# A change to a kernel

A Trainium2 kernel in raw Bass. Each change is traced through the code before it is run; then its result is given, and at the end why.

## The inputs

The reference program's inputs, by name, type and shape:

~~~text
L0_attn_inputs: float32 [1, 2048, 1024]
L0_attn_conv_w: float32 [3, 1024, 768]
L0_attn_conv_b: float32 [768]
L0_attn_wq: float32 [256, 16, 64]
L0_attn_bq: float32 [16, 64]
L0_attn_wk: float32 [256, 16, 64]
L0_attn_bk: float32 [16, 64]
L0_attn_wv: float32 [256, 16, 64]
L0_attn_bv: float32 [16, 64]
L0_attn_wo: float32 [16, 64, 256]
L0_attn_bo: float32 [256]
L0_attn_proj_w: float32 [256, 1024]
L0_attn_proj_b: float32 [1024]
L0_ffn_weight: float32 [1024, 1024]
L0_ffn_bias: float32 [1024]
L0_ffn_gate_w: float32 [8, 1024]
L0_ffn_in_channel_scale: float32 [8, 1024]
L0_ffn_out_channel_scale: float32 [8, 1024]
~~~

## The kernel

This version passes the check below. Parts that the changes do not touch are left out, as marked.

~~~python
from collections import namedtuple
from contextlib import ExitStack
import concourse.bass as bass
from concourse import mybir
F32 = mybir.dt.float32
F32R = mybir.dt.float32r
ALU = mybir.AluOpType
ACT = mybir.ActivationFunctionType
AX = mybir.AxisListType
P = 128
T = 2048
D = 1024
KD = D // P
E = 8
QROWS = 32
W = 256
WC = W // P
NCH = 3 * WC
TAPS = 3
H = 16
# ... lines 21 to 26 left out
HALF = 512
FTOK = 256
FT = FTOK // P
NG = T // FTOK
PIECES = [[], [0], [1], [2, 3]]
def wait(eng, sem, value):
    if not isinstance(value, int) or value > 0:
        eng.wait_ge(sem, value)
# ... lines 35 to 37 left out
def first_round(g):
    return isinstance(g, int) and g == 0
def early(g):
    return isinstance(g, int) and g < 2
def late(g):
# ... lines 43 to 49 stand in the diff
VectorSteps = namedtuple("VectorSteps", "start constants tile_stats mean_var stats normalise_tile normalise round_scales part_scales "
                                        "softmax scale low last_stats last_normalise differences body")
ScalarSteps = namedtuple("ScalarSteps", "copy_t sign_w copy_logits exponent copy_routing high copy_normed body")
TensorSteps = namedtuple("TensorSteps", "transposes logits logits_back routing in_scale normed body")
def feed_forward(nc, sems, set_up, turn, src, dst, w_t, bias, gate_t, ics, ocs, ident, X, conv, sb, banks):
# ... lines 55 to 63 stand in the diff
    l_full, l_copied, lt_full = sem("l_full"), sem("l_copied"), sem("lt_full")
# ... lines 65 to 71 left out
    y_stored = [sem(f"y_stored{p}") for p in range(2)]
# ... lines 73 to 79 left out
    wv = w_t.rearrange("(s k p) o -> s p k o", k=2, p=P)
# ... lines 81 to 88 left out
    ics3 = sb("ics3", [P, D], F32R)
    ocs3 = sb("ocs3", [P, D], F32R)
    hbias = sb("hbias", [P, D])
    gateT = sb("gateT", [P, (KD - 1) * E + QROWS])
    logT = sb("logT", [P, FTOK])
    four_to_one = sb("four_to_one", [P, E])
    rt4 = sb("rt4", [P, FT, P])
    rT = sb("rT", [P, 2, FTOK], F32R)
# ... lines 97 to 112 left out
        scale_rows = sb("ics_raw", [P, D])[:], sb("ocs_raw", [P, D])[:]
        rounded = sb("ics_hi", [P, D], F32R), sb("ocs_hi", [P, D], F32R)
# ... lines 115 to 177 left out
    def pool(pool):
# ... lines 179 to 199 left out
        def differences(g):
            quads = bass.ds(g * (FTOK // 4) + 1, FTOK // 4)
# ... lines 202 to 229 left out
    def vector(dve):
# ... lines 231 to 311 left out
        def low(g, p, k):
# ... lines 313 to 355 left out
        def differences(copied, first, count):
            quads = slice(first + 1, first + 1 + count)
# ... lines 358 to 399 left out
    def scalar(act):
        def copy_t(g, p, q):
            act.wait_ge(t_full, 4 * g + q + 1)
            wait(act, scaled, 8 * g - 16 + 2 * q + 2)
            bank = p_n if early(g) and q % 2 else p_t
            act.copy(xT[p][:, 2 * q:2 * q + 2, :], bank[:].rearrange("p (k t) -> p k t", k=2)).then_inc(t_copied, 1)
        def copy_logits(g):
            act.wait_ge(l_full, g + 1)
            act.copy(logT[:], p_r[:, 0:FTOK]).then_inc(l_copied, 1)
# ... lines 409 to 411 left out
        def copy_routing(g, p):
            act.wait_ge(r_full, g + 1)
            act.copy(rT[:, p, :], p_r[:, 0:FTOK]).then_inc(r_copied, 1)
        def high(g, p, k):
            act.wait_ge(scaled, 8 * g + k + 1)
# ... lines 417 to 423 stand in the diff
            k0 = c % 2 * 4
            bank = p_t if late(g) and c % 2 else p_n
            quads = bass.ds(g * (FTOK // 4) + (c // 2 * 32 + 1), 32)
            act.copy(Xp[:, k0:k0 + 4, :, quads], bank[:].rearrange("p (k s m) -> p k s m", k=4, s=4)).then_inc(n_copied, 1)
        def body(g, p):
            for q in range(4):
                act.wait_ge(o_full, 4 * g + q + 1)
                wait(act, m_scaled, 4 * g + q - 1)
# ... lines 432 to 570 left out
def first_phase(nc, sems, set_up, x, x1, w_t, bias, gate_t, ics, ocs, ident, X, conv):
    with ExitStack() as ctx:
        def sb(name, shape, dt=F32):
            if name == "w_raw":
                return nc.alloc_sbuf_tensor_at("f1_w_raw", shape, dt, offset=conv.at)
            return ctx.enter_context(nc.sbuf_tensor(f"f1_{name}", shape, dt))
        def ps(name, shape):
            return ctx.enter_context(nc.psum_tensor(f"f1_{name}", shape, F32))
        banks = tuple(ps(name, [P, HALF]) for name in ("p_t", "p_n", "p_r", "p_o")) + (ps("p_s", [P, 2, HALF]), ps("p_m", [P, 2, HALF]))
        first = feed_forward(nc, sems, set_up, 0, x, x1, w_t, bias, gate_t, ics, ocs, ident, X, conv, sb, banks)
# ... lines 581 to 683 left out
QUADS4 = T // 4
ROW = QUADS4 + 2
# ... lines 686 to 698 stand in the diff
            size = 4
            for n in shape[1:]:
                size *= n
            if offset is None:
                offset = self.end
                self.end += -(-size // 32) * 32
            return nc.alloc_sbuf_tensor_at(f"c_{name}", shape, dt, offset=offset)
        self.at = self.end = at
        self.vh = sb("vh", [P, 2, KD, QUADS4], F32R)
        self.vf = sb("vf", [P, 2, KD, QUADS4], F32, self.end)
# ... lines 709 to 737 stand in the diff
        j, c, h = n // (2 * NCH), n // 2 % NCH, n % 2
# ... lines 739 to 743 left out
        sp.dma_start(self.raw[:, h, taps, :], self.conv_w[c, h, :, taps, :]).then_inc(self.raw_loaded[h], 16)
# ... lines 745 to 755 left out
    def first_filter(self, dve, n, f):
        i, h = 2 * n + f, n % 2
        dve.wait_ge(self.outer_made, n + 1)
        if i >= RING:
# ... lines 760 to 766 stand in the diff
    shifted, plane_step = sem("shifted"), sem("plane_step")
# ... lines 768 to 774 stand in the diff
    vh, vf, vl, ring_f, ring, room, raw, Y = conv.vh, conv.vf, conv.vl, conv.ring_f, conv.ring, conv.room, conv.raw, conv.Y
    cb, ncb, used = conv.cb, conv.ncb, conv.used
    with ExitStack() as ctx:
        p_m = ctx.enter_context(nc.psum_tensor("c_p_m", [P, 2, 2, QUADS4], F32))
        p_u = ctx.enter_context(nc.psum_tensor("c_p_u", [P, 4, QUADS4], F32))
# ... lines 780 to 782 left out
        def plane(k, s, first=1):
# ... lines 784 to 787 left out
        def _(sp):
            sp.dma_start(cb[:], conv_b).then_inc(bias_loaded, 16)
            for n in range(2, PAIRS):
                conv.load(sp, n)
                if n == 4 * NCH + 3:
# ... lines 793 to 809 stand in the diff
                wait(pool, plane_step, 7 * k - 5)
                pool.tensor_tensor(room[:, 0], plane(k, 3, 0), plane(k, 1, 0), ALU.add).then_inc(shifted, 1)
                wait(pool, plane_step, 7 * k - 3)
                pool.tensor_tensor(room[:, 1], plane(k, 0, 2), plane(k, 0), ALU.subtract).then_inc(shifted, 1)
# ... lines 814 to 821 left out
        def _(act):
            def high(n, f):
                i, h = 2 * n + f, n % 2
                if n < 4 * NCH:
                    act.wait_ge(sum_made, i - 4 * NCH + 1)
                    source = p_u[:, 2 * h + f, :]
                else:
                    act.wait_ge(raw_loaded[h], 16 * (n // 2) + 16)
                    source = raw[:, h, 2 * f, :]
# ... lines 831 to 893 left out
            for n in range(4 * NCH + 2, PAIRS):
                for f in range(2):
                    high(n, f)
                if n % 2 and n >= 4 * NCH + 5:
# ... lines 898 to 903 stand in the diff
                w, r = plane(k, 3), plane(k, 2)
                dve.scalar_tensor_tensor(vf[:, 0, k, :], r, 2.0, w, ALU.mult, ALU.add).then_inc(data_ready, 1)
                dve.scalar_tensor_tensor(vf[:, 1, k, :], r, -2.0, w, ALU.mult, ALU.add).then_inc(data_ready, 1)
            def planes(k):
                done = 7 * k
                p0, p1, r, w = (plane(k, s) for s in range(4))
                dve.wait_ge(shifted, 2 * k + 2)
                wait(dve, plane_step, done)
                dve.scalar_tensor_tensor(p_u[:, 0, :], p1, -3.0, w, ALU.mult, ALU.add).then_inc(plane_step, 1)
                dve.scalar_tensor_tensor(p_u[:, 1, :], room[:, 0], 4.0, w, ALU.mult, ALU.add).then_inc(plane_step, 1)
                dve.scalar_tensor_tensor(p0, p0, -3.0, r, ALU.mult, ALU.add).then_inc(plane_step, 1)
                dve.scalar_tensor_tensor(r, r, -5.0, room[:, 1], ALU.mult, ALU.add).then_inc(plane_step, 1)
                dve.wait_ge(plane_step, done + 2)
                dve.scalar_tensor_tensor(p1, p1, -4.0, p_u[:, 1, :], ALU.mult, ALU.add).then_inc(plane_step, 1)
                dve.wait_ge(plane_step, done + 3)
                dve.tensor_tensor(w, p_u[:, 0, :], p0, ALU.subtract).then_inc(plane_step, 1)
                dve.tensor_tensor(p0, p_u[:, 0, :], p0, ALU.add).then_inc(plane_step, 1)
# ... lines 921 to 929 left out
            def finish(n, f):
# ... lines 931 to 933 left out
                else:
                    dve.wait_ge(filter_high, i - 4 * NCH + 1)
                    source = p_u[:, 2 * h + f, :] if n < 4 * NCH else raw[:, h, 2 * f, :]
# ... lines 937 to 1000 left out
            for n in range(4 * NCH, PAIRS):
# ... lines 1002 to 1011 left out
                if n % 2 and n >= 4 * NCH + 5:
                    m = (n - 4 * NCH - 5) // 2
# ... lines 1014 to 1019 stand in the diff
            conv.first_split_low(dve, NCH - 1)
        @block.tensor
        def _(pe):
            def bank_taken(n, f):
                if n < 2:
                    return
                if f == 0:
                    pe.wait_ge(first_taken, n - 1)
                elif n - 2 < NCH:
                    pe.wait_ge(second_taken, n - 1)
                elif n - 2 < 2 * NCH:
                    pe.wait_ge(first_taken, n - 1)
                else:
                    pe.wait_ge(y_final, n - 2 - 2 * NCH + 1)
            def product(n, h, f, q):
                j, c = n // NCH, n % NCH
                i, k = 4 * n + 2 * h + f, KQ * h + q
                slot, cols = i % RING, slice(q * P, q * P + P)
# ... lines 1038 to 1062 left out
GT = 4
GTOK = GT * P
AG = T // GTOK
QUADS = H // 4
# ... lines 1067 to 1071 left out
def general(first, last):
# ... lines 1073 to 1075 left out
    if not first:
        for n, u in enumerate((1, 3, 5, 7, 9, 11, 12, 13)):
            rounds[u].append(("proj", -1, n))
    after = [("wo", 0, m) for m in range(WC)]
# ... lines 1080 to 1091 stand in the diff
def number(g, first, last, step):
# ... lines 1093 to 1107 stand in the diff
    s_full, s_masked, s_max, s_bias, exp_done = sem("s_full"), sem("s_masked"), sem("s_max"), sem("s_bias"), sem("exp_done")
# ... lines 1109 to 1111 left out
    oo_hi, oo_lo = sem("oo_hi"), sem("oo_lo")
    x_loaded, x_biased, x_summed, x_stored = ([sem(f"{n}{t}") for t in range(GT)] for n in ("x_loaded", "x_biased", "x_summed", "x_stored"))
    x1v = x1.rearrange("(g t p) d -> g t p d", p=P, t=GT)
    x2v = x2.rearrange("(g t p) d -> g t p d", p=P, t=GT)
    with ExitStack() as ctx:
        def sb(name, shape, offset, dt=F32):
            return nc.alloc_sbuf_tensor_at(f"a_{name}", shape, dt, offset=conv.at + offset)
        def ps(name, shape):
            return ctx.enter_context(nc.psum_tensor(f"a_{name}", shape, F32))
        hi, lo = {}, {}
        for n, name in enumerate(WEIGHTS):
# ... lines 1123 to 1135 stand in the diff
        sums = sb("sums", [P, SLOTS, 4], 94272)
        start_cells = sb("start_cells", [P, 2], 94336)
        wp_raw = sb("wp_raw", [P, WC, D], 96256)
        lo["wp"] = sb("wp_lo", [P, WC, D], 96256, F32R)
        hi["wp"] = sb("wp_hi", [P, WC, D], 104448, F32R)
# ... lines 1141 to 1148 left out
        def second_sb(name, shape, dt=F32):
# ... lines 1150 to 1153 left out
            else:
# ... lines 1155 to 1157 left out
                small_at[0] += -(-size // 32) * 32
# ... lines 1159 to 1167 stand in the diff
        def parts(tensors):
            (lh, ll), (rh, rl) = tensors
            return ((lh, rh), (lh, rl), (ll, rh))
        def groups(eng, body):
            body(0, True, False)
            with eng.Fori(1, AG - 1) as g:
                body(g, False, False)
            body(AG - 1, False, True)
# ... lines 1176 to 1184 stand in the diff
                    sp.wait_ge(x_stored[n], 16 * before + 1)
                sp.dma_start(room, x1v[g, t]).then_inc(x_loaded[n], 16)
            def store_x(g, t):
                n, room, before = place(g, t)
                sp.wait_ge(x_summed[n], 2 * before + 2)
# ... lines 1190 to 1201 stand in the diff
                    for n in range(2):
                        sp.wait_ge(x_stored[n], 2 * 16 + 1)
                    s2.load_x(0, 0)
# ... lines 1205 to 1213 stand in the diff
                    store_x(g - 1, 0)
                    load_x(g - 1, 2)
# ... lines 1216 to 1229 stand in the diff
                s2.load_w(n)
            load_x(AG - 1, 0)
            load_x(AG - 1, 1)
            sp.wait_ge(pv_done, UNITS * AG)
# ... lines 1234 to 1236 left out
            sp.wait_ge(gen_full, number(AG - 1, False, True, ("wo", 0, WC - 1)) + 1)
# ... lines 1238 to 1250 left out
        def _(pool):
            s2 = second.pool(pool)
            pool.wait_ge(conv.first_taken, NCH)
            for a in range(4):
                rows = slice(32 * a, 32 * a + 32)
                wait(pool, mask_made, 3 * a)
                pool.memset(order[:], 0.0).then_inc(mask_made, 1)
                pool.wait_ge(mask_made, 3 * a + 1)
                pool.affine_select(out=order[:].rearrange("p (s m) -> p s m", s=4), in_=order[:].rearrange("p (s m) -> p s m", s=4),
                                   compare_op=ALU.is_ge, fill=MASKED, base=-(P - 1) * a,
                                   pattern=[[-1, 4], [-4, P // 4]], channel_multiplier=4).then_inc(mask_made, 1)
# ... lines 1262 to 1275 stand in the diff
                    add_bias(g - 1, 1)
                for u in range(UNITS):
                    pool.wait_ge(sum_inverted, UNITS * g + u + 1)
                    r = u % SLOTS
                    pool.tensor_tensor(s[:, r], s[:, r], sums[:, r].unsqueeze(2).broadcast_to([P, 4, P]),
# ... lines 1281 to 1286 stand in the diff
                    if last and u == 8:
                        s2.power(1)
                if last:
                    pool.wait_ge(s_full, UNITS * AG)
                    s2.zero_routing()
            groups(pool, body)
            for t in range(GT):
                add_bias(AG - 1, t)
            s2.power(2)
            s2.halve_bias()
            group_loop(pool, s2.body)
# ... lines 1298 to 1306 stand in the diff
                if what == "qk" and i % 2 == 0:
                    act.wait_ge(gen_full, count)
                    wait(act, s_full, UNITS * (g + offset) + 4 * (i // 4) - 4)
                    c = i // 2
                    act.activation(q[:, c // 2 % 2, c % 2, :], p, ACT.Identity, bias=bqs[:, c:c + 1]).then_inc(q_ready, 1)
                if what == "v":
                    act.wait_ge(gen_full, count)
                    wait(act, pv_done, UNITS * (g + offset))
                    act.copy(v[:, i // 2, i % 2 * HALF:i % 2 * HALF + HALF], p).then_inc(v_ready, 1)
                if what == "wo":
                    act.wait_ge(gen_full, count)
                    act.activation(oo[0][:, i, :], p, ACT.Identity, bias=bos[:, i:i + 1]).then_inc(oo_hi, 1)
            for c in range(NCH):
                conv.first_split_high(act, c)
# ... lines 1321 to 1329 stand in the diff
                for u in range(ROUNDS):
                    if u in TAKES_FIRST:
                        for step in rounds[u]:
                            n = number(g, first, last, step)
# ... lines 1334 to 1341 left out
                    if u not in TAKES_FIRST:
# ... lines 1343 to 1354 stand in the diff
                        s2.sign_w(0)
                        s2.sign_w(1)
                    if u >= V_LAG + 3 and (u - V_LAG - 3) % 4 == 0:
                        quad = (u - V_LAG - 3) // 4
                        act.wait_ge(pv_done, UNITS * g + 4 * quad + 4)
                        if not first:
                            act.wait_ge(gen_full, number(g, first, last, rounds[0][0]))
# ... lines 1362 to 1390 left out
        @block.vector
        def _(dve):
            s2 = second.vector(dve)
            for n in range(2):
# ... lines 1395 to 1404 stand in the diff
                if what == "qk" and i % 2 == 1:
                    dve.wait_ge(gen_full, count)
                    wait(dve, s_full, UNITS * (g + offset) + 4 * (i // 4) - 4)
                    c = i // 2
                    dve.tensor_scalar(kk[:, c // 2 % 2, c % 2, :], p, bks[:, c:c + 1], None, ALU.add).then_inc(k_ready, 1)
                if what == "wo":
                    dve.wait_ge(oo_hi, WC * (g + offset) + i + 1)
                    dve.scalar_tensor_tensor(oo[1][:, i, :], p, bos[:, i:i + 1], oo[0][:, i, :].bitcast(F32),
                                             ALU.add, ALU.subtract).then_inc(oo_lo, 1)
                if what == "proj":
                    n, room, before = place(g + offset, i // 2)
                    dve.wait_ge(gen_full, count)
                    dve.wait_ge(x_biased[n], before + 1)
                    cols = room[:, i % 2 * HALF:i % 2 * HALF + HALF]
                    dve.tensor_tensor(cols, p, cols, ALU.add).then_inc(x_summed[n], 1)
# ... lines 1420 to 1425 stand in the diff
                rounds, after = general(first, last)
                for u in range(ROUNDS):
                    if u < UNITS:
                        n, r = UNITS * g + u, u % SLOTS
                        dve.wait_ge(s_full, n + 1)
                        wait(dve, pt_full, n - SLOTS + 1)
# ... lines 1432 to 1434 left out
                        dve.tensor_reduce(sums[:, r], s[:, r], AX.X, ALU.max).then_inc(s_max, 1)
# ... lines 1436 to 1441 left out
                    for step in rounds[u]:
                        n = number(g, first, last, step)
                        take(g, n + 1, flat(first, last).index(step) % 2, step)
                    if T_LAG <= u < UNITS + T_LAG:
                        n, w = UNITS * g + u - T_LAG, u - T_LAG
# ... lines 1447 to 1455 stand in the diff
                                s2.tile_stats(h, h, (u - 6 * h) // 2)
# ... lines 1457 to 1464 left out
                    if u >= V_LAG + 3 and (u - V_LAG - 3) % 4 == 0:
                        quad = (u - V_LAG - 3) // 4
                        for i in range(2):
                            c = 2 * quad + i
                            dve.wait_ge(o_hi, KH * g + c + 1)
                            dve.scalar_tensor_tensor(oT[1][:, c, :], p_o[:, i, :], bvs[:, c:c + 1], oT[0][:, c, :].bitcast(F32),
                                                     ALU.add, ALU.subtract).then_inc(o_lo, 1)
                if first:
                    dve.wait_ge(wp_hi, 1)
                    dve.tensor_tensor(lo["wp"][:], wp_raw[:], hi["wp"][:].bitcast(F32), ALU.subtract).then_inc(wp_lo, 1)
# ... lines 1475 to 1493 left out
        def _(pe):
            s2 = second.tensor(pe)
            def bank_taken(g, step):
                what, offset, i = step
                g = g + offset
                if what == "qk":
                    wait(pe, k_ready if i % 2 else q_ready, 2 * QUADS * g + i // 2 + 1)
                if what == "v":
                    wait(pe, v_ready, 2 * GT * g + i + 1)
                if what == "wo":
                    wait(pe, oo_lo, WC * g + i + 1)
# ... lines 1505 to 1521 stand in the diff
                if what == "proj":
                    pe.wait_ge(oo_lo, WC * g + WC)
                    tokens, cols = slice(i // 2 * P, i // 2 * P + P), slice(i % 2 * HALF, i % 2 * HALF + HALF)
                    pairs = [(a[:, c, tokens], b[:, c, cols]) for c in range(WC) for a, b in parts((oo, (hi["wp"], lo["wp"])))]
                for n, (a, b) in enumerate(pairs):
                    if what == "wo" and n % 3 == 0:
                        pe.wait_ge(o_lo, KH * g + n // 3 + 1)
                    mm = pe.matmul(p_g[:, bank, :], a, b, start=n == 0, stop=n == len(pairs) - 1)
                mm.then_inc(gen_full, 1)
# ... lines 1531 to 1537 stand in the diff
                    product(g, n % 2, step)
                for u in range(ROUNDS):
                    if u < UNITS and u % 2 == 0:
                        quad, t0 = u // GT, u % GT
                        if t0 == 0:
                            pe.wait_ge(q_ready, 2 * QUADS * g + 2 * quad + 2)
                            pe.wait_ge(k_ready, 2 * QUADS * g + 2 * quad + 2)
                        wait(pe, s_masked, UNITS * g + u)
                        for b in range(4):
                            c, tokens = b // 2, slice((t0 + b % 2) * P, (t0 + b % 2) * P + P)
# ... lines 1548 to 1598 left out
            pe.wait_ge(conv.y_final, NCH)
            groups(pe, body)
            pe.wait_ge(wp_lo, 1)
            two_before = [("wo", 0, m) for m in range(WC)] + AFTER
# ... lines 1603 to 1610 left out
            for step in AFTER[-2:]:
                bank_taken(AG - 1, step)
            group_loop(pe, s2.body)
# ... lines 1614 to 1620 stand in the diff
        set_up = [sems.enter_context(nc.semaphore(f"f_{name}")) for name in SET_UP]
        with nc.Block() as block:
            @block.gpsimd
            def _(pool):
                pool.memset(ident[:], 0.0).then_inc(zeroed, 1)
                pool.wait_ge(zeroed, 1)
                pool.affine_select(out=ident[:], in_=ident[:], compare_op=ALU.not_equal, fill=1.0, base=0,
                                   pattern=[[-1, P]], channel_multiplier=1)
# ... lines 1629 to 1641 stand in the diff
    from concourse import mybir as _mybir
# ... lines 1643 to 1670 left out
~~~

## The check

Each version is built for the chip and then run in the instruction-level simulator with its race detector on. The run must end, and the outputs must be finite and agree with the reference within bounds. A version can fail by a data race, a semaphore race, a deadlock, NaN or inf, wrong values, a read of memory that it has not written, or a refusal by the build. The simulator fills memory that was never written with NaN and refuses most reads of bytes that still belong to an earlier tile. The race detector takes semaphore waits and drains, with what follows from them, as order. Queue order serves between TensorE's matmuls and transposes, except in the row-tile case below; on another engine it does not order a compute instruction's write after an earlier compute instruction's read, whatever the distance. It also counts as data races, when nothing orders them, two engines on one PSUM bank and 32-partition quadrant, reads included; two matmuls from different row tiles of one tiling mode into one bank and quadrant; and two Pool instructions in which different Q7 cores both read or both write the same 16 partitions, the cores being counted from each operand's start partition. A wait on an engine's compute instruction covers its earlier compute instructions. Most reads of SBUF or PSUM bytes last written under another tensor's name are refused, padding included.

## Change 1, to the kernel above

~~~diff
--- before.py
+++ after.py
@@ -43,7 +43,8 @@
     return isinstance(g, int) and g == NG - 1
 def exists(g):
     return not isinstance(g, int) or 0 <= g < NG
-SET_UP = ("first_loaded", "gate_loaded", "bias_loaded", "scales_loaded", "rows_zeroed", "adder_scales", "bias_halved", "w_signed")
+SET_UP = ("first_loaded", "gate_loaded", "bias_loaded", "scales_loaded", "rows_zeroed", "adder_scales", "bias_halved", "w_signed",
+          "w_loaded0", "w_loaded1", "w_loaded2", "w_loaded3")
 Phase = namedtuple("Phase", "sync pool vector scalar tensor")
 SyncSteps = namedtuple("SyncSteps", "load_x load_tiles load_gate load_scales load_w load_bias load_res store stored body")
 PoolSteps = namedtuple("PoolSteps", "zero_gate zero_scales set_half zero_routing power halve_bias body")
@@ -55,9 +56,9 @@
     tag = f"f{turn + 1}"
     def sem(name):
         return sems.enter_context(nc.semaphore(f"{tag}_{name}"))
-    first_loaded, gate_loaded, bias_loaded, scales_loaded, rows_zeroed, adder_scales, bias_halved, w_signed = set_up
+    first_loaded, gate_loaded, bias_loaded, scales_loaded, rows_zeroed, adder_scales, bias_halved, w_signed = set_up[:8]
+    w_loaded = set_up[8:]
     x_loaded = [sem(f"x_loaded{p}") for p in range(2)]
-    w_loaded = [sem(f"w_loaded{s}") for s in range(4)]
     consts = sem("consts")
     ln_stats, ln_mean, ln_var, ln_rstd, x_normed = (sem(n) for n in ("ln_stats", "ln_mean", "ln_var", "ln_rstd", "x_normed"))
     t_full, t_copied = sem("t_full"), sem("t_copied")
@@ -417,7 +418,7 @@
             wait(act, m_full, 4 * g - 4)
             act.copy(a_hi[p][:, k, :], scale_bank(g, k)[:, FTOK:HALF]).then_inc(hi_done, 1)
         def sign_w(k):
-            act.wait_ge(w_loaded[k // 2], 16)
+            act.wait_ge(w_loaded[k // 2], 16 + 16 * turn)
             act.activation(wsign[:, k, :], w_raw[:, k, :], ACT.Sign).then_inc(w_signed, 1)
         def copy_normed(g, c):
             act.wait_ge(n_full, 4 * g + c + 2)
@@ -686,13 +687,17 @@
 KQ = KD // 2
 STAGES = 3
 RING = 3
+XS_AT = (0, 32768, 16384)
+LATER = (T - 512) // 16
 PAIRS = STAGES * NCH * 2
 ENTRIES = 2 * PAIRS
 UNITS_C = STAGES * NCH
+def by_position(tokens):
+    return tokens.rearrange("p (t s m) -> p t s m", s=4, m=P // 4)
 def by_tile(planes):
     return planes.rearrange("p s (t m) -> p t s m", t=GT)
 class Convolution:
-    def __init__(self, nc, sems, at, conv_w):
+    def __init__(self, nc, sems, at, conv_w, out):
         def sem(name):
             return sems.enter_context(nc.semaphore(f"c_{name}"))
         def sb(name, shape, dt=F32, offset=None):
@@ -709,29 +714,79 @@
         self.vl = sb("vl", [P, 2, KD, QUADS4], F32R)
         self.ring_f = sb("ring_f", [P, RING, 2, KQ * P], F32, self.end)
         self.ring = sb("ring", [P, RING, 2, KQ * P], F32R)
+        self.room_at = self.end
         self.room = sb("room", [P, 3, QUADS4])
         self.raw = sb("raw", [P, 2, TAPS, KQ * P])
+        self.Y_at = self.end
         self.Y = sb("Y", [P, NCH, 4, QUADS4])
         self.cb, self.ncb = sb("cb", [P, NCH]), sb("ncb", [P, NCH])
-        self.conv_w = conv_w
+        self.conv_w, self.out = conv_w, out
         self.raw_loaded = [sem(f"raw_loaded{h}") for h in range(2)]
         self.outer_scaled, self.outer_made, self.sum_made = sem("outer_scaled"), sem("outer_made"), sem("sum_made")
         self.filter_high, self.filter_ready = sem("filter_high"), sem("filter_ready")
         self.chunk_used = sem("chunk_used")
-        self.first_taken, self.y_final, self.y_stored = sem("first_taken"), sem("y_final"), sem("y_stored")
-        self.xs = [sb("xs_hi", [P, NCH, GTOK], F32R, at), sb("xs_lo", [P, NCH, GTOK], F32R, at + 4 * 2 * KD * QUADS4)]
+        self.first_taken, self.y_final = sem("first_taken"), sem("y_final")
+        self.room_high = sb("room_high", [P, 4, QUADS4 - GTOK // 4], F32R, self.room_at)
+        self.Y_low = sb("Y_low", [P, NCH, 4, QUADS4], F32R, self.Y_at)
+        self.xs = [sb(f"xs{j}", [P, 2, WC, 4, GTOK // 4], F32R, at + XS_AT[j]) for j in range(3)]
         self.xs_hi, self.xs_lo = sem("xs_hi"), sem("xs_lo")
+        self.out_high, self.out_low = sem("out_high"), sem("out_low")
+        self.high_stored, self.low_stored = sem("high_stored"), sem("low_stored")
+    def planes(self, c, start, count):
+        planes = self.Y[:, c, :, start:start + count]
+        return planes if c < 2 * WC else planes.rearrange("p s (t m) -> p t s m", m=P // 4)
+    def first(self, c, part):
+        first = self.xs[c // WC][:, part, c % WC]
+        return first if c < 2 * WC else first.rearrange("p s m -> p (s m)").rearrange("p (t s m) -> p t s m", s=4, m=P // 4)
     def first_split_high(self, act, c):
-        act.wait_ge(self.chunk_used, 16 * (UNITS_C - 1) + c // KQ * 8 + c % KQ + 1)
+        act.wait_ge(self.chunk_used, 16 * (UNITS_C - 1) + (8 if c >= 2 * WC else 4))
         act.wait_ge(self.first_taken, 2 * NCH + c + 1)
         act.wait_ge(self.y_final, c + 1)
-        tokens = by_tile(self.Y[:, c, :, 0:GTOK // 4])
-        act.copy(self.xs[0][:, c, :].rearrange("p (t s m) -> p t s m", t=GT, s=4), tokens).then_inc(self.xs_hi, 1)
+        act.copy(self.first(c, 0), self.planes(c, 0, GTOK // 4)).then_inc(self.xs_hi, 1)
     def first_split_low(self, dve, c):
-        high, low = (x[:, c, :].rearrange("p (t s m) -> p t s m", t=GT, s=4) for x in self.xs)
-        tokens = by_tile(self.Y[:, c, :, 0:GTOK // 4])
         dve.wait_ge(self.xs_hi, c + 1)
-        dve.tensor_tensor(low, tokens, high.bitcast(F32), ALU.subtract).then_inc(self.xs_lo, 1)
+        dve.tensor_tensor(self.first(c, 1), self.planes(c, 0, GTOK // 4), self.first(c, 0).bitcast(F32), ALU.subtract).then_inc(self.xs_lo, 1)
+    def out_split_high(self, act, c, n):
+        if n == 0:
+            wait(act, self.high_stored, self.high_stores(c))
+            act.wait_ge(self.first_taken, 2 * NCH + c + 1)
+            act.wait_ge(self.y_final, c + 1)
+        if c < 2 * WC:
+            source, to = self.Y[:, c, n, GTOK // 4:], self.room_high[:, n, :]
+        else:
+            source, to = self.planes(c, GTOK // 4 + LATER * n, LATER), by_position(self.room_high[:, n, :])
+        act.copy(to, source).then_inc(self.out_high, 1)
+    def out_split_low(self, dve, c):
+        dve.wait_ge(self.out_high, 4 * c + 4)
+        if c < 2 * WC:
+            dve.tensor_tensor(self.Y_low[:, c, :, GTOK // 4:], self.Y[:, c, :, GTOK // 4:], self.room_high[:].bitcast(F32),
+                              ALU.subtract).then_inc(self.out_low, 1)
+        else:
+            place = c - 2 * WC
+            dve.wait_ge(self.low_stored, 48 * (place + 1))
+            for n in range(4):
+                last = dve.tensor_tensor(by_position(self.Y_low[:, place, n, GTOK // 4:]), self.planes(c, GTOK // 4 + LATER * n, LATER),
+                                         by_position(self.room_high[:, n, :]).bitcast(F32), ALU.subtract)
+            last.then_inc(self.out_low, 1)
+    def high_stores(self, c):
+        return 48 * min(c, 2 * WC) + 16 * max(c - 2 * WC, 0)
+    low_stores = high_stores
+    def store_high(self, sp, c):
+        sp.wait_ge(self.out_high, 4 * c + 4)
+        if c < 2 * WC:
+            for g in range(AG - 1):
+                quads = slice(g * GTOK // 4, (g + 1) * GTOK // 4)
+                sp.dma_start(self.out[0][c // WC, g, :, 0, c % WC], self.room_high[:, :, quads].bitcast(F32)).then_inc(self.high_stored, 16)
+        else:
+            sp.dma_start(self.out[1][:, 0, c % WC], self.room_high[:].bitcast(F32)).then_inc(self.high_stored, 16)
+    def store_low(self, sp, c):
+        sp.wait_ge(self.out_low, c + 1)
+        if c < 2 * WC:
+            for g in range(AG - 1):
+                quads = slice((g + 1) * GTOK // 4, (g + 2) * GTOK // 4)
+                sp.dma_start(self.out[0][c // WC, g, :, 1, c % WC], self.Y_low[:, c, :, quads].bitcast(F32)).then_inc(self.low_stored, 16)
+        else:
+            sp.dma_start(self.out[1][:, 1, c % WC], self.Y_low[:, c - 2 * WC, :, GTOK // 4:].bitcast(F32)).then_inc(self.low_stored, 16)
     def used(self, i):
         return 8 * (i // 2 + 1) if i < 4 else 4 * (i + 1)
     def load(self, sp, n):
@@ -760,7 +815,7 @@
             dve.wait_ge(self.chunk_used, self.used(i - RING))
         dve.scalar_tensor_tensor(self.ring_f[:, i % RING, 0, :], self.raw[:, h, 1, :], -2.0 if f else 2.0, self.raw[:, h, 0, :],
                                  ALU.mult, ALU.add).then_inc(self.filter_ready, 1)
-def conv_phase(nc, block, sems, conv, conv_b, Yd, X, attention_weights, x_room):
+def conv_phase(nc, block, sems, conv, conv_b, X, attention_weights, x_room, mask_made):
     def sem(name):
         return sems.enter_context(nc.semaphore(f"c_{name}"))
     bias_loaded, bias_negated = sem("bias_loaded"), sem("bias_negated")
@@ -768,7 +823,7 @@
     data_hi, data_ready = sem("data_hi"), sem("data_ready")
     second_taken = sem("second_taken")
     y_scaled, y_added = sem("y_scaled"), sem("y_added")
-    first_taken, y_final, y_stored = conv.first_taken, conv.y_final, conv.y_stored
+    first_taken, y_final = conv.first_taken, conv.y_final
     w_loaded, w_hi, w_lo = sem("w_loaded"), sem("w_hi"), sem("w_lo")
     raw_loaded, outer_made, sum_made = conv.raw_loaded, conv.outer_made, conv.sum_made
     filter_high, filter_ready, chunk_used = conv.filter_high, conv.filter_ready, conv.chunk_used
@@ -793,17 +848,14 @@
                     for m, w in enumerate(attention_weights):
                         sp.wait_ge(data_ready, 32 + (6, 8, 14, 16)[m])
                         sp.dma_start(w_parts[m][0], w).then_inc(w_loaded, 16)
-                c = (n - 4 * NCH - 4) // 2
-                if n >= 4 * NCH + 4 and n % 2 == 0:
-                    sp.wait_ge(y_final, c + 1)
-                    sp.wait_ge(first_taken, 2 * NCH + c + 1)
-                    sp.wait_ge(y_added, 5 * c + 5)
-                    sp.dma_start(Yd[c], Y[:, c].rearrange("p s m -> p (s m)")).then_inc(y_stored, 16)
-            for c in range(NCH - 2, NCH):
-                sp.wait_ge(y_final, c + 1)
-                sp.wait_ge(first_taken, 2 * NCH + c + 1)
-                sp.wait_ge(y_added, 5 * c + 5)
-                sp.dma_start(Yd[c], Y[:, c].rearrange("p s m -> p (s m)")).then_inc(y_stored, 16)
+                c = (n - 4 * NCH - 6) // 2
+                if n >= 4 * NCH + 6 and n % 2 == 0:
+                    conv.store_high(sp, c)
+                if n >= 4 * NCH + 6 and n % 2:
+                    conv.store_low(sp, c)
+            for c in range(NCH - 3, NCH - 1):
+                conv.store_high(sp, c)
+                conv.store_low(sp, c)
         @block.gpsimd
         def _(pool):
             def shift(k):
@@ -898,6 +950,12 @@
                     m = (n - 4 * NCH - 5) // 2
                     act.wait_ge(w_loaded, 16 * len(w_parts))
                     act.copy(w_parts[m][1], w_parts[m][0]).then_inc(w_hi, 1)
+                    if m == 0:
+                        act.wait_ge(mask_made, 12)
+                    for s in range(4):
+                        conv.out_split_high(act, m, s)
+            for s in range(4):
+                conv.out_split_high(act, NCH - 2, s)
         @block.vector
         def _(dve):
             def first_data(k):
@@ -1014,6 +1072,8 @@
                     dve.wait_ge(w_hi, m + 1)
                     whole, high, low = w_parts[m]
                     dve.tensor_tensor(low, whole, high.bitcast(F32), ALU.subtract).then_inc(w_lo, 1)
+                    conv.out_split_low(dve, m)
+            conv.out_split_low(dve, NCH - 2)
             for c in range(NCH - 1):
                 conv.first_split_low(dve, c)
             add(UNITS_C - 1)
@@ -1080,12 +1140,11 @@
     if not last:
         for n, part in enumerate((0, 2, 1, 3)):
             rounds[14 + n].append(("qk", 1, part))
-        after = [("v", 1, n) for n in range(2 * GT)] + after
+        after = after + [("v", 1, n) for n in range(2 * GT)]
     return rounds, after
 BEFORE = [("qk", 0, part) for part in range(4)] + [("v", 0, n) for n in range(2 * GT)]
 AFTER = [("proj", 0, n) for n in range(2 * GT)]
 TAKES_FIRST = (0, 2, 4, 6, 8, 10, 14, 15)
-SPLIT_ROUNDS = (11, 12, 13, 14, 15, 16)
 def flat(first, last):
     rounds, after = general(first, last)
     return sum(rounds, []) + after
@@ -1093,15 +1152,16 @@
     start = len(BEFORE) if first else len(BEFORE) + len(flat(True, False)) + len(flat(False, False)) * (g - 1)
     return start + flat(first, last).index(step)
 SECOND_AT = dict(wsign=0, w_raw=0, xin=4 * 4 * ROW * 4, y=6 * 4 * ROW * 4)
-SECOND_FROM_CONV = dict(xT0=0, ics_hi=12288, rt4=16384, ocs_hi=20480, rT=24576, logT=26624, xT1=32768, ocs3=61440, ocs_raw=61440, a_hi0=65536, ics3=73728, ics_raw=73728,
+SECOND_FROM_CONV = dict(xT0=0, ics_hi=8192, rt4=12288, ocs3=16384, ocs_raw=16384, ics3=20480, ics_raw=20480, ocs_hi=24576, rT=28672,
+                        logT=30720, xT1=32768, a_hi0=65536,
                         a_lo0=77824, res=112640, oscale=120832, hbias=124928, a_hi1=129024, a_lo1=137216)
 SECOND_SMALL = 94368
-def attention_phase(nc, block, sems, conv, Yd, x1, x2, x_room, x_at, wp, bq, bk, bv, bo, bp, ident, second_phase):
+def attention_phase(nc, block, sems, conv, mask_made, x1, x2, x_room, x_at, wp, bq, bk, bv, bo, bp, ident, second_phase):
     def sem(name):
         return sems.enter_context(nc.semaphore(f"a_{name}"))
-    proj_loaded, bias_loaded, mask_made = sem("proj_loaded"), sem("bias_loaded"), sem("mask_made")
+    proj_loaded, bias_loaded = sem("proj_loaded"), sem("bias_loaded")
     wp_hi, wp_lo = sem("wp_hi"), sem("wp_lo")
-    y_loaded = [sem(f"y_loaded{s}") for s in range(2)]
+    xs_loaded = [sem(f"xs_loaded{j}") for j in range(3)]
     xs_hi, xs_lo = conv.xs_hi, conv.xs_lo
     gen_full = sem("gen_full")
     q_ready, k_ready, v_ready = sem("q_ready"), sem("k_ready"), sem("v_ready")
@@ -1123,13 +1183,12 @@
             for part, w in enumerate((hi, lo)):
                 w[name] = x_room[:, 2 * n + part, 0:WC * HE].rearrange("p (c n) -> p c n", c=KH if name == "wo" else WC)
         xs = conv.xs
-        oo = [x[:, 2 * WC:NCH, :] for x in xs]
-        q = sb("q", [P, 2, 2, GTOK], 12288)
-        kk = sb("kk", [P, 2, 2, GTOK], 20480)
-        bps = sb("bps", [P, D], 28672)
+        oo = [sb("oo_hi", [P, WC, GTOK], 61440, F32R), sb("oo_lo", [P, WC, GTOK], 73728, F32R)]
+        q = sb("q", [P, 2, 2, GTOK], 8192)
+        kk = sb("kk", [P, 2, 2, GTOK], 24576)
+        bps = sb("bps", [P, D], 40960)
         v = sb("v", [P, GT, HE], 45056)
         s = sb("s", [P, SLOTS, 4, P], 65536)
-        yc = sb("yc", [P, 2, 4, GTOK // 4], 73728)
         pt = sb("pt", [P, SLOTS, 4, P], 77824)
         residual = sb("residual", [P, 2, D], 86016)
         nmx = sb("nmx", [P, SLOTS, 4], 94208)
@@ -1159,9 +1218,10 @@
                 assert small_at[0] <= conv.at + 96256
             return nc.alloc_sbuf_tensor_at(f"f2_{name}", shape, dt, offset=offset)
         second = second_phase(second_sb, (p_s[:, 0, :], p_s[:, 1, :], p_t[:, 0, :], p_t[:, 1, :], p_o, p_g))
-        Yp = Yd.rearrange("c p (s m) -> c p s m", s=4)
-        def tokens(c):
-            return by_tile(yc[:, c % 2])
+        def moving(j, part, c):
+            return by_tile(xs[j][:, part, c])
+        def stationary(part, c, t):
+            return xs[2][:, part, c].rearrange("p s m -> p (s m)")[:, t * P:(t + 1) * P]
         def place(g, t):
             n, before = (t, 0 if t >= 2 else 2 * g) if isinstance(g, int) and g == AG - 1 else (t % 2, 2 * g + t // 2)
             return n, residual[:, n, :] if n < 2 else v[:, n, :], before
@@ -1176,9 +1236,6 @@
         @block.sync
         def _(sp):
             s2 = second.sync(sp)
-            def load_y(g, c):
-                sp.wait_ge(xs_lo, NCH * g + c - 1)
-                sp.dma_start(yc[:, c % 2], Yp[c, :, :, bass.ds(g * (GTOK // 4), GTOK // 4)]).then_inc(y_loaded[c % 2], 16)
             def load_x(g, t):
                 n, room, before = place(g, t)
                 if n < 2:
@@ -1190,12 +1247,13 @@
                 sp.dma_start(x2v[g, t], room).then_inc(x_stored[n], 16)
             for to, of in ((bqs, bq), (bks, bk), (bvs, bv), (bos, bo)):
                 sp.dma_start(to[:], of).then_inc(bias_loaded, 16)
-            sp.wait_ge(conv.y_stored, 16)
+            sp.wait_ge(conv.low_stored, 48)
             sp.wait_ge(xs_lo, 1)
             sp.dma_start(wp_raw[:], wp).then_inc(proj_loaded, 16)
             sp.wait_ge(conv.chunk_used, 16 * UNITS_C)
             sp.dma_start(bps[:], bp.partition_broadcast(P)).then_inc(proj_loaded, 16)
-            sp.wait_ge(conv.y_stored, 16 * NCH)
+            conv.store_high(sp, NCH - 1)
+            conv.store_low(sp, NCH - 1)
             def body(g, first, last):
                 if last:
                     sp.wait_ge(gen_full, number(g - 1, False, False, ("v", 1, 2 * GT - 1)) + 1)
@@ -1205,9 +1263,6 @@
                     s2.load_x(1, 1)
                     s2.load_gate()
                     s2.load_scales()
-                if not last:
-                    load_y(g + 1, 0)
-                    load_y(g + 1, 1)
                 if not first:
                     load_x(g - 1, 0)
                     load_x(g - 1, 1)
@@ -1216,14 +1271,8 @@
                     store_x(g - 1, 1)
                     load_x(g - 1, 3)
                     store_x(g - 1, 2)
-                if not last:
-                    load_y(g + 1, 2)
-                    load_y(g + 1, 3)
                 if not first:
                     store_x(g - 1, 3)
-                if not last:
-                    load_y(g + 1, 4)
-                    load_y(g + 1, 5)
             groups(sp, body)
             sp.wait_ge(gen_full, number(AG - 1, False, True, ("qk", 0, 4 * QUADS - 1)) + 1)
             for n in range(KD // 2):
@@ -1262,14 +1311,26 @@
                 pool.wait_ge(mask_made, 3 * a + 2)
                 pool.tensor_copy(mask[rows, :], order[rows, :]).then_inc(mask_made, 1)
             pool.wait_ge(proj_loaded, 2 * 16)
+            values = conv.out[1].bitcast(F32R).rearrange("p a c s m -> p (a c) (s m)")
+            def load_xs(g, j):
+                if j < 2:
+                    pool.dma_start(xs[j][:], conv.out[0][j, g - 1].bitcast(F32R)).then_inc(xs_loaded[j], 16)
+                else:
+                    parts_of_group = values[:, :, bass.ds((g - 1) * GTOK, GTOK)]
+                    pool.dma_start(xs[2][:].rearrange("p a c s m -> p (a c) (s m)"), parts_of_group).then_inc(xs_loaded[j], 16)
+            pool.wait_ge(conv.high_stored, conv.high_stores(NCH))
+            pool.wait_ge(conv.low_stored, conv.low_stores(NCH))
             def add_bias(g, t):
                 n, room, before = place(g, t)
                 pool.wait_ge(x_loaded[n], 16 * before + 16)
                 pool.tensor_tensor(room, room, bps[:], ALU.add).then_inc(x_biased[n], 1)
             def body(g, first, last):
+                if not last:
+                    pool.wait_ge(v_ready, 2 * GT * g + 2 * GT)
+                    load_xs(g + 1, 2)
                 if last:
                     s2.zero_gate()
-                    pool.wait_ge(xs_lo, NCH * AG)
+                    pool.wait_ge(v_ready, 2 * GT * g + 2 * GT)
                     s2.zero_scales()
                 if not first:
                     add_bias(g - 1, 0)
@@ -1281,6 +1342,9 @@
                                        ALU.mult).then_inc(probs_ready, 1)
                     if not first and u in (5, 9):
                         add_bias(g - 1, (5, 9).index(u) + 2)
+                    if not last and u in (11, 12):
+                        pool.wait_ge(gen_full, number(g, first, last, ("qk", 0, 4 * QUADS - 13 + u)) + 1)
+                        load_xs(g + 1, u - 11)
                     if last and u == 3:
                         s2.set_half()
                         s2.power(0)
@@ -1298,9 +1362,6 @@
         @block.scalar
         def _(act):
             s2 = second.scalar(act)
-            def split_high(g, c):
-                act.wait_ge(y_loaded[c % 2], 48 * g + 16 * (c // 2) - 32)
-                act.copy(xs[0][:, c, :].rearrange("p (t s m) -> p t s m", t=GT, s=4), tokens(c)).then_inc(xs_hi, 1)
             def take(g, count, bank, step):
                 what, offset, i = step
                 p = p_g[:, bank, :]
@@ -1321,9 +1382,11 @@
             act.wait_ge(bias_loaded, 4 * 16)
             for n, step in enumerate(BEFORE):
                 take(0, n + 1, n % 2, step)
+                if step[0] == "v" and step[2] < 4:
+                    conv.out_split_high(act, NCH - 1, step[2])
             act.wait_ge(proj_loaded, 2 * 16)
-            act.wait_ge(conv.y_stored, 16 * NCH)
-            act.wait_ge(proj_loaded, 2 * 16)
+            act.wait_ge(conv.low_stored, conv.high_stores(NCH))
+            act.wait_ge(xs_lo, NCH)
             act.copy(hi["wp"][:], wp_raw[:]).then_inc(wp_hi, 1)
             def body(g, first, last):
                 rounds, after = general(first, last)
@@ -1343,12 +1406,6 @@
                         for step in rounds[u]:
                             n = number(g, first, last, step)
                             take(g, n + 1, flat(first, last).index(step) % 2, step)
-                    for c in range(NCH):
-                        if not last and u == SPLIT_ROUNDS[c]:
-                            reader = ("qk", 0, 4 * QUADS - 2 + c // 2) if c < 2 * WC else ("proj", -1, 2 * GT - 1)
-                            if reader in flat(first, last):
-                                act.wait_ge(gen_full, number(g, first, last, reader) + 1)
-                            split_high(g + 1, c)
                     if last and u >= UNITS:
                         s2.copy_t(0, 0, u - UNITS)
                     if last and u == UNITS + 1:
@@ -1395,10 +1452,6 @@
                 dve.memset(start_cells[:, n:n + 1], 0.0).then_inc(x_stored[n], 1)
             s2.start()
             s2.constants()
-            def split_low(g, c):
-                dve.wait_ge(xs_hi, NCH * g + c + 1)
-                high, low = (x[:, c, :].rearrange("p (t s m) -> p t s m", t=GT, s=4) for x in xs)
-                dve.tensor_tensor(low, tokens(c), high.bitcast(F32), ALU.subtract).then_inc(xs_lo, 1)
             def take(g, count, bank, step):
                 what, offset, i = step
                 p = p_g[:, bank, :]
@@ -1420,6 +1473,7 @@
             dve.wait_ge(bias_loaded, 4 * 16)
             for n, step in enumerate(BEFORE):
                 take(0, n + 1, n % 2, step)
+            conv.out_split_low(dve, NCH - 1)
             dve.wait_ge(proj_loaded, 2 * 16)
             dve.wait_ge(mask_made, 12)
             def body(g, first, last):
@@ -1447,9 +1501,6 @@
                         dve.wait_ge(pt_full, n + 1)
                         wait(dve, pv_done, n - w % 2 - 2)
                         dve.tensor_copy(pt[:, w % SLOTS].rearrange("p h t -> p (h t)"), p_t[:, w % 2, :]).then_inc(pt_copied, 1)
-                    for c in range(NCH):
-                        if not last and u == SPLIT_ROUNDS[c] + 1:
-                            split_low(g + 1, c)
                     if last:
                         for h in range(2):
                             if u in (6 * h, 6 * h + 2):
@@ -1505,17 +1556,24 @@
                 if what == "proj":
                     n, _, before = place(g, i // 2)
                     wait(pe, x_summed[n], 2 * before + i % 2 + 1)
+            def activations_ready(g, j):
+                if isinstance(g, int) and g == 0:
+                    pe.wait_ge(xs_lo, WC * (j + 1))
+                else:
+                    pe.wait_ge(xs_loaded[j], 16 * g)
             def product(g, bank, step):
                 what, offset, i = step
                 g = g + offset
                 if what == "qk":
-                    pe.wait_ge(xs_lo, NCH * g + (i % 2 + 1) * WC)
-                    name, c0, out = ("wq", "wk")[i % 2], i % 2 * WC, slice(i // 2 * P, i // 2 * P + P)
-                    pairs = [(a[:, c, out], b[:, c0 + c, :]) for c in range(WC) for a, b in parts(((hi[name], lo[name]), xs))]
+                    activations_ready(g, i % 2)
+                    name, out = ("wq", "wk")[i % 2], slice(i // 2 * P, i // 2 * P + P)
+                    pairs = [(a[:, c, out], moving(i % 2, part, c)) for c in range(WC)
+                             for a, part in parts(((hi[name], lo[name]), (0, 1)))]
                 if what == "v":
-                    pe.wait_ge(xs_lo, NCH * g + NCH)
-                    tokens, cols = slice(i // 2 * P, i // 2 * P + P), slice(i % 2 * HALF, i % 2 * HALF + HALF)
-                    pairs = [(a[:, 2 * WC + c, tokens], b[:, c, cols]) for c in range(WC) for a, b in parts((xs, (hi["wv"], lo["wv"])))]
+                    activations_ready(g, 2)
+                    cols = slice(i % 2 * HALF, i % 2 * HALF + HALF)
+                    pairs = [(stationary(part, c, i // 2), b[:, c, cols]) for c in range(WC)
+                             for part, b in parts(((0, 1), (hi["wv"], lo["wv"])))]
                 if what == "wo":
                     out = slice(i * P, i * P + P)
                     pairs = [(a[:, c, out], b[:, c, :]) for c in range(KH) for a, b in parts(((hi["wo"], lo["wo"]), oT))]
@@ -1531,7 +1589,7 @@
             def body(g, first, last):
                 rounds, after = general(first, last)
                 steps = flat(first, last)
-                two_before = (BEFORE[-2:] if first else [("wo", -1, m) for m in range(WC)]) + steps
+                two_before = BEFORE[-2:] + steps
                 def general_product(step):
                     n = steps.index(step)
                     bank_taken(g, two_before[n])
@@ -1614,7 +1672,8 @@
 def macaron_kernel(nc, x, conv_w, conv_b, wq, bq, wk, bk, wv, bv, wo, bo, wp, bp, w_t, bias, gate_t, ics, ocs, out):
     x1 = nc.dram_tensor("x_after_ffn1", (T, D), F32).ap()
     x2 = nc.dram_tensor("x_after_attention", (T, D), F32).ap()
-    conv_out = nc.dram_tensor("conv_out", (NCH, P, T), F32).ap()
+    conv_out = (nc.dram_tensor("query_key_parts", (2, AG - 1, P, 2, WC, 4, GTOK // 4), F32).ap(),
+                nc.dram_tensor("value_parts", (P, 2, WC, 4, LATER * 4), F32).ap())
     with ExitStack() as sems, ExitStack() as ctx:
         ident = ctx.enter_context(nc.sbuf_tensor("ident", [P, P], F32))
         zeroed = sems.enter_context(nc.semaphore("zeroed"))
@@ -1629,13 +1688,14 @@
         x_at = nc.sbuf_base
         with nc.sbuf_tensor("X", [P, KD, 4 * ROW], F32) as X:
             x_room = nc.alloc_sbuf_tensor_at("x_room", [P, KD, 4 * ROW], F32R, offset=x_at)
-            conv = Convolution(nc, sems, nc.sbuf_base, conv_w)
+            conv = Convolution(nc, sems, nc.sbuf_base, conv_w, conv_out)
             first_phase(nc, sems, set_up, x, x1, w_t, bias, gate_t, ics, ocs, ident, X, conv)
             def second_phase(sb, banks):
                 return feed_forward(nc, sems, set_up, 1, x2, out, w_t, bias, gate_t, ics, ocs, ident, None, None, sb, banks)
+            mask_made = sems.enter_context(nc.semaphore("a_mask_made"))
             with nc.Block() as block:
-                conv_phase(nc, block, sems, conv, conv_b, conv_out, X, (wq, wk, wv, wo), x_room)
-                attention_phase(nc, block, sems, conv, conv_out, x1, x2, x_room, x_at, wp, bq, bk, bv, bo, bp, ident, second_phase)
+                conv_phase(nc, block, sems, conv, conv_b, X, (wq, wk, wv, wo), x_room, mask_made)
+                attention_phase(nc, block, sems, conv, mask_made, x1, x2, x_room, x_at, wp, bq, bk, bv, bo, bp, ident, second_phase)
 def kernel(**inputs):
     import numpy as _np
     import concourse.bacc as _bacc
~~~

### Trace

1. Hunks in diff order.
- `SET_UP`, `feed_forward`, `sign_w`: the four `w_loaded` semaphores become common to both feed-forwards; the wait becomes `16 + 16 * turn`.
- `Convolution`: new `room_high` over `room`, `Y_low` over `Y`, three `xs` tiles; new split and store methods; semaphores `out_high`, `out_low`, `high_stored`, `low_stored`.
- `conv_phase`: SP stores the high and low parts; scalar and vector make them; `Yd` and `y_stored` go.
- `general`, the layouts: "v" follows "wo"; `q`, `kk`, `bps`, `oo` move; `yc` goes.
- Attention SP: `load_y` goes, `wp_raw` waits on `low_stored`, chunk 5 is stored.
- Pool: `load_xs` by DMA; scalar and vector lose their split steps; tensor gets `activations_ready`.
- `macaron_kernel`: two DRAM tensors, and `mask_made` made earlier.

2. `w_loaded`. The first phase brings each to 16 and the second to 32. `sign_w` waits for 16 at turn 0 and 32 at turn 1, which agrees. The lines of `load_w` are left out.

3. Layout, in bytes from `conv.at`. `vh` is 0..32768, `vf`/`vl` 32768..65536, the ring 65536..77824 (3*2*512*4 = 12288), `room` 77824..83968, `raw` ..96256, `Y` 96256..145408, 8192 for each chunk. `room_high` is 4*384*4 = 6144, exactly `room`. Each `xs` tile is 2*2*4*128*4 = 8192: 0..8192, 32768..40960, 16384..24576. `q` takes 8192..16384, `kk` 24576..32768, `bps` 40960..45056, `v` starts at 45056, `oo` is 4096 each at 61440 and 73728. None of these overlap.

4. Does `xs` overwrite live convolution data? xs0 covers `vh[:, 0, 0:4]`, xs1 `vl[:, 0, 0:4]`, xs2 `vh[:, 1, 0:4]`. The old wait, `c // KQ * 8 + c % KQ + 1`, put k = 4 of part 0 after count 8, so the last unit uses part 0 with k 0..3, then part 1 with k 0..3. The waits 4 and 8 fit that order.

5. Names and shapes. For c < 4, `Y_low[:, c, :, 128:]` is written over `Y[:, c, :, 128:]` with identical positions, and only `store_low` reads it afterwards; `first_split` reads `Y` at 0:128, still written as `Y`. For c = 4 and 5 `LATER` = 96, so `planes` gives t = 3, s = 4, m = 32 and `by_position` splits 384 the same way. The reads match the writes.

6. Can `room_high` be overwritten while its store reads it? `out_split_high(c, 0)` waits for `high_stored` at `48 * min(c, 4) + 16 * max(c - 4, 0)`: 0, 48, 96, 144, 192, 208. Each is the total of every store issued so far, so no later store can fill it. Closed.

7. Does `pt` (from 77824) overwrite `room_high` under the store of chunk 5? Pool waits `conv.high_stores(NCH)` = 224 before `groups`, and `pt` descends from probabilities that Pool scales. Closed.

8. SP sequence. At n = 30..35 it stores chunks 0, 1, 2; the tail `range(NCH - 3, NCH - 1)` stores 3 and 4; chunk 5 is stored in the attention part. Could that cycle? Chunk 5's high part is made among scalar's `BEFORE` takes and needs `high_stored` 208, issued already. `xs_lo` 6 comes from vector before them. SP reaches `store_high(5)` once `chunk_used` is at 288, which needs nothing from it. No cycle is seen.

9. Where do the low parts of chunks 4 and 5 go? `place = c - 2 * WC` is 0 and 1, so chunk 4 goes into `Y_low[:, 0, :, 128:]`, inside 96256..104448. Vector first waits `low_stored` for `48 * (place + 1)`. That 48 shares the semaphore with the stores of chunks 1 to 3, already possibly in flight; the Trainium skill's DMA page says that DMAs in flight on one semaphore can fill each other's counts. The wait is meant for chunk 0's three stores, and its strength is doubtful.

10. Who else uses 96256..104448? `wp_raw = sb("wp_raw", [P, WC, D], 96256)` takes 2*1024*4 = 8192 bytes, all of `Y[0]`. Its load is
`sp.wait_ge(conv.low_stored, 48)`, `sp.wait_ge(xs_lo, 1)`, `sp.dma_start(wp_raw[:], wp)`.
By then SP has issued `store_low(4)`, `sp.dma_start(self.out[1][:, 1, c % WC], self.Y_low[:, c - 2 * WC, :, GTOK // 4:]...)`, which reads those same bytes. Is its completion waited for? That store brings `low_stored` to 4*48 + 16 = 208; the wait asks for 48, which chunk 0's stores satisfy.

11. Does `xs_lo` 1 cover it? It comes from `first_split_low(0)`, after `out_split_low(4)` on vector, which orders the write of `Y_low[:, 0]`, not the store's read. `first_split_high(0)` waits `chunk_used`, `first_taken`, `y_final`: no store. The bias loads between carry only `bias_loaded`. Does one queue order them? The Trainium skill's DMA page makes the completion semaphore the ordering between DMAs, and the same engine or queue no substitute. So no wait here covers `store_low(4)`'s read before the load of `wp_raw`. Before the change only chunk 0's store read these bytes, and one store's count sufficed; with `place`, a second tenant has come.

12. Chunk 5's place is `Y_low[:, 1]`, under `hi["wp"]` at 104448. Scalar waits `low_stored` at 224, the grand total, and `xs_lo` 6 before writing it. That side closes.

13. Group loads. `load_xs(g + 1, 2)` waits `v_ready` 8g + 8, all of group g's values taken. `load_xs` of 0 and 1 at rounds 11 and 12 wait the "qk" products 14 and 15, the last readers of xs0 and xs1; products in rounds 14 onward wait `xs_loaded[j]` at 16g, one DMA per group. DRAM contents are covered by the two totals of 224. Closed.

14. Weighing. The load of `wp_raw` against chunk 4's low store has no wait between them on any schedule. The shared count in step 9 is a second, weaker doubt. The forecast is a data race between two DMAs over `Y[0]`.

Verdict before the run: it fails with a data race (chance of passing: 21 in 100).

### Result

The version failed with a data race.

~~~text
RaceCondition: Single-core race (core 0)
WRITE(c_room_high_80) without proper synchronization with prior op READ(c_room_high_80) which is DVE instruction #689, but this WRITE is only synchronized with DVE instructions through #686.
Prior Instruction I-4271 : DVE TensorTensor wait:S[c_out_high]>=16 out=[dt.float32r@c_Y_low_81_set+6272:[[12288, 128], [512, 4], [1, 384]]] in=[dt.float32@c_Y_77_set+6272:[[12288, 128], [512, 4], [1, 384]], dt.float32@c_room_high_80_set:[[1536, 128], [1, 1536]]] op=AluOpType.subtract  update:S[c_out_low]++1
Current Instruction I-3762 : ACT TensorCopy wait:S[c_y_final]>=5 out=[dt.float32r@c_room_high_80_set:[[1536, 128], [1, 384]]] in=[dt.float32@c_Y_77_set+8320:[[12288, 128], [32, 3], [512, 4], [1, 32]]]  update:S[c_out_high]++1
~~~

## Trying a fix

The message's write is scalar's first copy of chunk 4 into `room_high` (`Y` offset 8320 = 4*2048 + 128). The prior read, DVE #689, is `out_split_low(3)` (6272 = 3*2048 + 128, `out_high` 16); scalar is ordered only after DVE #686. `out_split_high` waits 192 on `high_stored`, which covers the stores' reads, but vector is a second reader of `room_high`. Step 6 overlooked it. The new split methods set this off; a repair needs `out_low` at c before chunk c's first copy.

Two waits on `low_stored` count fewer stores than can have been issued. Vector's `48 * (place + 1)` leaves issued stores of later chunks uncounted (step 9); the patch raises it to 192 and 208. The `wp_raw` load's 48 omits chunk 4's store from `Y_low[:, 0]` (steps 10 and 11); the patch raises it to 208.

~~~diff
--- before.py
+++ after.py
@@ -750,4 +750,5 @@
         if n == 0:
             wait(act, self.high_stored, self.high_stores(c))
+            wait(act, self.out_low, c)
             act.wait_ge(self.first_taken, 2 * NCH + c + 1)
             act.wait_ge(self.y_final, c + 1)
@@ -764,5 +765,5 @@
         else:
             place = c - 2 * WC
-            dve.wait_ge(self.low_stored, 48 * (place + 1))
+            dve.wait_ge(self.low_stored, self.low_stores(c))
             for n in range(4):
                 last = dve.tensor_tensor(by_position(self.Y_low[:, place, n, GTOK // 4:]), self.planes(c, GTOK // 4 + LATER * n, LATER),
@@ -1248,5 +1249,5 @@
             for to, of in ((bqs, bq), (bks, bk), (bvs, bv), (bos, bo)):
                 sp.dma_start(to[:], of).then_inc(bias_loaded, 16)
-            sp.wait_ge(conv.low_stored, 48)
+            sp.wait_ge(conv.low_stored, conv.low_stores(NCH - 1))
             sp.wait_ge(xs_lo, 1)
             sp.dma_start(wp_raw[:], wp).then_inc(proj_loaded, 16)
~~~

Scalar now follows the low split of chunk c - 1 before reusing `room_high`. Vector reaches that split without chunk c, so no cycle appears. Each changed `low_stored` wait asks for every store issued so far, and the next store is ordered after it; chunk 3's low store needs only `out_low` 4, already given. The remaining risk is a second fault in the rearranged attention phase or in left-out waits, which the first race stopped the run from reaching. Chance of passing: 66 in 100.

The patched version passed the check.

The run confirms that the patched version passes; it was not run on a chip. The `out_low` wait cures the reported race: a high copy can no longer overlap the previous chunk's low subtract. The `low_stored` hunks were not tested alone, so the run does not show that the check needs them; `wp_raw` now loads after chunk 4's low store.

## Why change 1 failed

The rule comes from the check: only semaphore waits and drains order two engines. Before the change `room_high` did not exist, and SP stored `Y` directly after `y_final`, so no staging buffer was reused there. A chip can be harmed (not run): the Trainium skill's overview says that engines are independent and meet only through semaphores. A vector engine running late would subtract a later chunk's high values.

The trace in hindsight. The outcome was reached by a wrong cause. Step 6 decided it: it asked only about `room_high` "while its store reads it", so its "Closed" holds for the store alone and leaves out vector's read; its counts 0 to 208 hold.

Step 14 names the wrong pair for this run: "The forecast is a data race between two DMAs over `Y[0]`". The reported pair is a scalar write and a vector read.

Steps 9, 10 and 11 do name waits that leave issued stores uncounted, but the failing run reported neither. The patched version raises both, and its pass does not show that either would have failed the check. Step 2 rested on left-out lines.

To carry over. When a change gives one staging buffer both a DMA store and a second engine as readers, list every reader and match each one to a wait, direct or through other waits, before the next overwrite; a store's completion count does not by itself cover the other reader.
